# A change to a kernel

A Trainium2 kernel in raw Bass. Each change is traced through the code before it is run; then its result is given, and at the end why.

## The inputs

From the reference program:

~~~python
kernel_name = 'mk_conv_seq_d2_conv_nchw64_r2_2a6a9c'
~~~

The reference program's inputs, by name, type and shape:

~~~text
x: float32 [8, 32, 128, 128]
L0_conv_conv_w: float32 [72, 32]
L0_conv_bn_gamma: float32 [72]
L0_conv_bn_beta: float32 [72]
L0_conv_bn_mean: float32 [72]
L0_conv_bn_var: float32 [72]
L0_conv_lamb_l: float32 [32]
L0_conv_lamb_h: float32 [32]
L0_conv_inside_all: float32 [32, 1, 1]
L1_conv_w1: float32 [32, 32, 20, 20]
~~~

## The kernel

This version passes the check below. Parts that the changes do not touch are left out, as marked.

~~~python
from contextlib import ExitStack
import numpy as np
import concourse.bass as bass
from concourse import mybir
N, C, H = 8, 32, 128
MODES = 20
GROUPS, TAPS = 8, 9
J, Q, S = 4, 3, 2
SQ = S * Q
PLANE = SQ * MODES
HALFP = Q * MODES
HALF = 33
NW = 2 * HALF
NF = MODES + 1
TRIPLES = 12
BPAD = 32
REACH = 4
LOWER = 12
SLOTS = 12
EDGE = SLOTS - 1
LANES = MODES + 1
MAIN = EDGE * LANES
NTAB = MAIN + 9
FILTERS = GROUPS * TAPS
KROWS = 80
FREQ = ([2, 1, 0, 19, 18, 3, 4, 5, 15, 16, 17], [6, 7, 8, 12, 13, 14, 9, 10, 11, None, None])
FORWARD = ((2, -1), (5, 1), (0, 1), (6, 1))
MIRROR = ((2, 1), (10, -1), (5, -1), (8, -1))
DC_SLOT = 2
O_LT = 0
O_RU = O_LT + 2 * 64
O_BT = O_RU + 4 * 64
O_L = O_BT + N * N
O_EYE = O_L + 6 * 64
O_EX = O_EYE + 4 * C
O_TW = O_EX + J * PLANE
O_LH = O_TW + NW
O_TURN = O_LH + 3 * H
NC128 = O_TURN + S * Q * C
P_TAB = 0
P_OWN = 4 * NTAB
P_LH = P_OWN + 3 * C
P_BN = P_LH + 3 * C
NPAR = P_BN + 4
def frequency(s, j, q):
    a = min(Q * j + q, MODES // 2)
    return a if s == 0 else (MODES - a) % MODES
def column(s, b):
    return b if s == 0 else (MODES - b) % MODES
def channel_order():
    return np.array([2 * (g * 8 + t * 4 + i) + e for t in range(2) for g in range(2)
                     for e in range(2) for i in range(4)])
def gaussian():
    k = np.exp(-0.5 * np.arange(-REACH, REACH + 1, dtype=np.float32) ** 2)
    return (k / k.sum()).astype(np.float64)
def blur_matrix(n):
    k = gaussian()
    m = np.zeros((n, n))
    for o in range(n):
        for i in range(2 * REACH + 1):
            m[o, min(max(o + i - REACH, 0), n - 1)] += k[i]
    return m
def constants():
# ... lines 64 to 76 left out
    lt = np.tile(lt.reshape(H // 2, 2 * 64), (2, 1))
# ... lines 78 to 86 left out
    ru = np.tile(ru, (2, 1))
# ... lines 88 to 123 left out
        half, (at, step) = j // 2, FORWARD[j]
# ... lines 125 to 157 left out
    for b in range(MODES):
        tw[0, 0, b], tw[0, 1, b] = np.cos(th * h * b), -np.sin(th * h * (b + 1))
        tw[1, 0, b], tw[1, 1, b] = -np.sin(th * h * b), -np.cos(th * h * (b + 1))
    rows = blur_matrix(H)
    tw = (tw.reshape(128, H) @ rows.T)[:, kept] * (0.5 / (H * H))
    tw[:, HALF] = 0
# ... lines 164 to 171 left out
    wide[:, O_RU:O_BT] = ru
    wide[:, O_BT:O_L] = blur_matrix(N).T.reshape(1, -1)
    wide[:, O_L:O_EYE] = lsum
    wide[:, O_EYE:O_EX] = eye
# ... lines 176 to 178 left out
    for s in range(S):
        for q in range(Q):
            at = O_TURN + (s * Q + (q if s == 0 else Q - 1 - q)) * C
            wide[q * C:(q + 1) * C, at:at + C] = blur_matrix(C).T[:, order]
    narrow = np.zeros((KROWS, P_LH), np.float32)
    narrow[:, P_TAB:P_OWN] = tab.reshape(KROWS, -1)
    group = channel_order() // (C // GROUPS)
    narrow[:FILTERS, P_OWN:P_OWN + C] = (np.arange(FILTERS) // TAPS)[:, None] == group[None]
    narrow[FILTERS, P_OWN + C:P_OWN + 2 * C] = 1
    narrow[FILTERS + 1, P_OWN + 2 * C:P_LH] = -1
    return wide, narrow
def hartley_conv_kernel(nc, x, wide, narrow, conv_wt, mix_w, out):
    fp32 = mybir.dt.float32
    ALU = mybir.AluOpType
    ACT = mybir.ActivationFunctionType
    HC = C // 2
    RING = 3
    def view(ap, *dims):
        return bass.AP(tensor=ap.tensor, offset=ap.offset, ap=[ap.ap[0], *[list(d) for d in dims]])
    def from_(n, least):
        return not isinstance(n, int) or n >= least
    ctx = ExitStack()
    with ctx:
        def sb(name, shape):
            return ctx.enter_context(nc.sbuf_tensor(name, shape, fp32))
        def sem(name):
            return ctx.enter_context(nc.semaphore(name))
        x_ring = sb("x_ring", [128, RING, HC, 2, H])
        k_wide = sb("k_wide", [128, NC128])
        k_tab = sb("k_tab", [KROWS, NPAR])
        conv_sb = sb("conv_sb", [C, FILTERS])
        w_sb = sb("w_sb", [128, S * Q * MODES, C])
        y_sb = sb("y_sb", [128, 2, 8, 4, 32])
        spec = sb("spec", [128, 2, SLOTS, 32])
        prod = sb("prod", [128, 2, EDGE, LANES])
        edges = sb("edges", [128, 6, 32])
        edges_t = sb("edges_t", [128, 6, C])
        basis = sb("basis", [128, C])
        bn = sb("bn", [KROWS, 6])
        gain = sb("gain", [KROWS, 3, C])
        gmask = sb("gmask", [KROWS, C])
        lf = sb("lf", [96, 1])
        warm = sb("warm", [KROWS, 1])
        kb = sb("kb", [KROWS, C])
        parts = sb("parts", [128, 2, 2, HALFP])
        spread = sb("spread", [128, N, PLANE])
        acc = sb("acc", [128, N, PLANE])
        idle = sb("idle", [128, 256])
        mixin = sb("mixin", [128, HALFP, J, 3, N])
        mixed = sb("mixed", [Q * C, N, S * J, BPAD])
        modes = sb("modes", [128, 2, (C + 2) * NF + 1])
        cols = sb("cols", [128, 2, TRIPLES, NW])
        rows = sb("rows", [128, 2, C // 2, 2, H])
        ps = ctx.enter_context(nc.psum_tensor("ps", [128, 8, 512], fp32))
        tables_in, turn_in, filter_in, sums_in, rest_in = map(
            sem, ("tables_in", "turn_in", "filter_in", "sums_in", "rest_in"))
        weights_in = [sem(f"weights_in{i}") for i in range(2)]
        x_in = [sem(f"x_in{i}") for i in range(2 * RING)]
        idle_ready, cleared = sem("idle_ready"), sem("cleared")
        s1_done, y_out, s2_done, spec_out = map(sem, ("s1_done", "y_out", "s2_done", "spec_out"))
        setup, root_done, logit_done, lf_done, kb_done, coef_done = map(
            sem, ("setup", "root_done", "logit_done", "lf_done", "kb_done", "coef_done"))
        edge_done, edges_out, prod_done, basis_done, basis_out, sums_done, parts_done = map(
            sem, ("edge_done", "edges_out", "prod_done", "basis_done", "basis_out", "sums_done", "parts_done"))
        spread_done, acc_done, last_share = map(sem, ("spread_done", "acc_done", "last_share"))
        zeroed, mixin_dve, mixin_act, mix_done, mixed_act, mixed_dve = map(
            sem, ("zeroed", "mixin_dve", "mixin_act", "mix_done", "mixed_act", "mixed_dve"))
        gaps_zero, turned, modes_act, modes_dve, t_done, cols_act, cols_dve = map(
            sem, ("gaps_zero", "turned", "modes_act", "modes_dve", "t_done", "cols_act", "cols_dve"))
        f_done, rows_act, rows_dve = map(sem, ("f_done", "rows_act", "rows_dve"))
        out_done = [sem(f"out_done{i}") for i in range(2)]
        B_Z, B_COEF, B_SMALL = 4, 6, 7
        AT_LOGIT, AT_BASIS, AT_SUM = 0, 16, 64
        B_T, B_F = 3, (5, 6, 7)
        B_TURN, B_MIX = 1, 5
        def const(offset, *dims):
            return view(k_wide[:, offset:offset + 1], *dims)
        block = ctx.enter_context(nc.Block())
        CHUNKS = [(s, r, 6 if s == 0 else 5) for s in range(3) for r in range(2)]
        PLACED = (1, 1, 2, 2, 3, 3)
        ROUND = 3
        @block.sync
        def _(sp):
            by_pair = x.rearrange("n (i e) (k r) w -> n (e k) i (r w)", e=2, r=2)
            def load(n, g):
                u = n % RING
                if n >= RING:
                    sp.wait_ge(s1_done, 2 * (n - RING) + g + 1)
                sp.dma_start(x_ring[:, u, 8 * g:8 * g + 8, :, :].rearrange("p i r w -> p i (r w)"),
                             by_pair[n, :, 8 * g:8 * g + 8, :]).then_inc(x_in[2 * u + g], 16)
            load(0, 0)
            sp.dma_start(k_wide[:, O_RU:O_BT], wide[:, O_RU:O_BT]).then_inc(turn_in, 16)
            load(0, 1)
            load(1, 0)
            sp.dma_start(k_tab[:, :], narrow).then_inc(filter_in, 16)
            sp.dma_start(conv_sb[:, :], conv_wt).then_inc(filter_in, 16)
            load(1, 1)
            sp.dma_start(k_wide[:, O_BT:O_TW], wide[:, O_BT:O_TW]).then_inc(sums_in, 16)
            load(2, 0)
            load(2, 1)
            part = S * Q * MODES // 2
            for n in range(3, N):
                for g in range(2):
                    load(n, g)
                if n < 5:
                    cut = slice((n - 3) * part, (n - 2) * part)
                    sp.dma_start(w_sb[:, cut, :], mix_w[:, cut, :]).then_inc(weights_in[n - 3], 16)
                if n == 5:
                    sp.dma_start(k_wide[:, O_TW:], wide[:, O_TW:]).then_inc(rest_in, 16)
            to_pair = out.rearrange("n (k g) h w -> n k (g h w)", g=2).rearrange("n k (q e) -> n q k e", e=2 * H)
            def store(n, u):
                for s in range(3):
                    sp.wait_ge(rows_act, n * ROUND + PLACED[2 * s])
                    sp.wait_ge(rows_dve, n * ROUND + PLACED[2 * s])
                    pairs = to_pair[bass.ds(n, 1), :, s:HC:3, :].rearrange("a q k e -> q (a k) e")
                    sp.dma_start(pairs, rows[:, u, s:HC:3, :, :].rearrange("q k r w -> q k (r w)")
                                 ).then_inc(out_done[u], 16)
            for n in range(2):
                store(n, n)
            with sp.Fori(1, N // 2) as it:
                for u in range(2):
                    store(it * 2 + u, u)
            for u in range(2):
                sp.wait_ge(out_done[u], 48 * (N // 2))
        @block.tensor
        def _(pe):
            def keep_busy(count):
                for _ in range(count):
                    nc.tensor.matmul(ps[:, 0, 0:256], idle[:, 0:128], idle[:, :], start=True, stop=True)
            def stage1(n, g):
# ... lines 309 to 312 left out
                for r in range(2):
                    for e in range(2):
                        rows_in = slice(64 * e, 64 * e + 64)
                        for t in range(2):
                            last = nc.tensor.matmul(ps[64 * t:64 * t + 64, 2 * g + e, :],
                                                    k_wide[rows_in, O_LT + 64 * r:O_LT + 64 * r + 64],
                                                    x_ring[rows_in, u, 8 * g + 4 * t:8 * g + 4 * t + 4, r, :],
                                                    start=(r == 0), stop=(r == 1))
                last.then_inc(s1_done, 1)
            def stage2(n, g):
                if n == 0 and g == 0:
# ... lines 324 to 327 left out
                for block_w in range(4):
                    for t in range(2):
                        rows_in = slice(64 * t, 64 * t + 64)
                        for half in range(2):
                            last = nc.tensor.matmul(
# ... lines 333 to 335 left out
                                start=(block_w == 0), stop=(block_w == 3))
                last.then_inc(s2_done, 1)
            def logits(n):
                if n == 0:
                    pe.wait_ge(filter_in, 32)
                pe.wait_ge(spec_out, n + 1)
                if n > 0:
                    pe.wait_ge(parts_done, n)
                nc.tensor.matmul(ps[0:FILTERS, B_SMALL, AT_LOGIT:AT_LOGIT + 1], conv_sb[:, :],
                                 spec[0:C, n % 2, DC_SLOT, 0:1], start=True, stop=True).then_inc(logit_done, 1)
            def coefficients(n):
                pe.wait_ge(kb_done, n + 1)
                if n > 0:
                    pe.wait_ge(prod_done, n)
                for quad in range(4):
                    last = nc.tensor.matmul(ps[32 * quad:32 * quad + 32, B_COEF, 0:NTAB], kb[:, :],
                                            k_tab[:, P_TAB + quad * NTAB:P_TAB + (quad + 1) * NTAB],
                                            start=True, stop=True)
                last.then_inc(coef_done, 1)
            def edge_sums(n):
                if n == 0:
                    pe.wait_ge(sums_in, 16)
                pe.wait_ge(edges_out, n + 1)
                for k in range(3):
                    for side in range(2):
                        i = 3 * side + k
                        last = nc.tensor.matmul(ps[64 * side:64 * side + 64, B_SMALL, AT_BASIS:AT_BASIS + C],
                                                const(O_L + 64 * i, (1, 64)), edges_t[:, i, :],
                                                start=(k == 0), stop=(k == 2))
                last.then_inc(basis_done, 1)
            def mode_sums(n):
                pe.wait_ge(prod_done, n + 1)
                pe.wait_ge(basis_out, n + 1)
                u = n % 2
                def out_at(j, lo, hi):
                    return ps[32 * j:32 * j + 32, B_SMALL, AT_SUM + lo:AT_SUM + hi]
                def plus_minus(half, sign):
                    return const(O_EYE + (half * 2 + sign) * C, (1, C))
# ... lines 374 to 384 left out
                for j in range(J):
                    last = nc.tensor.matmul(out_at(j, 0, PLANE), basis[:, :], const(O_EX + j * PLANE, (1, PLANE)),
                                            start=False, stop=True)
                last.then_inc(sums_done, 1)
            pe.wait_ge(idle_ready, 1)
            keep_busy(6)
            pe.wait_ge(tables_in, 16)
            for n in range(N):
# ... lines 393 to 408 left out
            logits(N - 1)
            keep_busy(2)
            coefficients(N - 1)
            keep_busy(3)
            edge_sums(N - 1)
            mode_sums(N - 1)
            pe.wait_ge(rest_in, 16)
            keep_busy(8)
            for half in weights_in:
                pe.wait_ge(half, 16)
            pe.wait_ge(mixin_dve, 1)
            pe.wait_ge(mixin_act, 1)
            for b in range(MODES):
                for q in range(Q):
                    at = (b % 8) * 2 * J * N
                    for s in range(S):
                        last = nc.tensor.matmul(
                            view(ps[q * C:(q + 1) * C, B_MIX + b // 8, at:at + 1], (1, 2 * J * N)),
                            w_sb[:, (s * Q + q) * MODES + b, :],
                            mixin[:, q * MODES + b, :, 1 - s:3 - s, :], start=(s == 0), stop=(s == 1))
                if b % 8 == 7 or b == MODES - 1:
                    last.then_inc(mix_done, 1)
            def turn(n):
                if from_(n, 1):
                    pe.wait_ge(modes_act, n)
                    pe.wait_ge(modes_dve, n)
                for s in range(S):
                    for j in range(J):
                        here = [q for q in range(Q) if (Q * j + q <= MODES // 2 if s == 0
                                                        else 0 < Q * j + q < MODES // 2)]
                        a = Q * j + here[0] if s == 0 else MODES - (Q * j + here[-1])
                        first = here[0] if s == 0 else Q - 1 - here[-1]
                        size = len(here) * C
                        for quad in range(4):
                            to = a + quad % 2
                            bank, slot = (0, to) if to < LOWER else (1, to - LOWER)
                            last = nc.tensor.matmul(
                                ps[32 * quad:32 * quad + 32, B_TURN + bank, slot * C:slot * C + size],
                                mixed[:, n, s * J + j, :],
                                k_wide[0:Q * C, O_TURN + (s * Q + first) * C:O_TURN + (s * Q + first) * C + size],
                                start=True, stop=True)
                last.then_inc(turned, 1)
            def await_modes(n):
                pe.wait_ge(modes_act, n + 1)
                pe.wait_ge(modes_dve, n + 1)
                if from_(n, 1):
                    pe.wait_ge(cols_act, n)
                    pe.wait_ge(cols_dve, n)
            def to_columns(n, u):
                for t in range(TRIPLES):
                    first = t // 6 * HC + t % 6 * 3
                    for half in (slice(0, 64), slice(64, 128)):
                        last = nc.tensor.matmul(ps[half, B_T + t // 6, (t % 6) * NW:(t % 6 + 1) * NW],
                                                modes[half, u, first * NF:first * NF + 64],
                                                k_wide[half, O_TW:O_TW + NW], start=True, stop=True)
                    if t in (5, TRIPLES - 1):
                        last.then_inc(t_done, 1)
            def to_rows(n, u, part, next_columns=False):
                if part == 0:
                    pe.wait_ge(cols_act, n + 1)
                    pe.wait_ge(cols_dve, n + 1)
                for k in range(3 * part, 3 * part + 3):
                    s, r, nt = CHUNKS[k]
                    if k >= 3:
                        pe.wait_ge(rows_dve if k % 2 == 0 else rows_act, n * ROUND + PLACED[k - 3])
                    elif from_(n, 1):
                        pe.wait_ge(rows_dve if k % 2 == 0 else rows_act, (n - 1) * ROUND + PLACED[k + 3])
                    if k == 2 and next_columns:
                        await_modes(n + 1)
                    for g in range(2):
                        last = nc.tensor.matmul(ps[64 * g:64 * g + 64, B_F[k % 3], 0:nt * NW],
                                                const(O_LH + s * H + r * H // 2, (1, H // 2)),
                                                cols[:, u, 6 * g:6 * g + nt, :], start=True, stop=True)
                    last.then_inc(f_done, 1)
            keep_busy(2)
            pe.wait_ge(gaps_zero, 1)
            pe.wait_ge(mixed_dve, 1)
            pe.wait_ge(mixed_act, 1)
            turn(0)
            keep_busy(2)
            await_modes(0)
            to_columns(0, 0)
            turn(1)
            for n in range(N):
                to_rows(n, n % 2, 0, next_columns=n + 1 < N)
                if n + 1 < N:
                    to_columns(n + 1, (n + 1) % 2)
                if n + 2 < N:
                    turn(n + 2)
                to_rows(n, n % 2, 1)
        def place_modes(copy, bank, u):
            lo, size = (0, LOWER) if bank == 0 else (LOWER, NF - LOWER)
            return copy(view(modes[:, u, lo:lo + 1], (NF, C), (1, size)),
                        view(ps[:, B_TURN + bank, 0:1], (1, C), (C, size)))
        def place_rows(copy, k, u):
            s, r, nt = CHUNKS[k]
            return copy(view(rows[:, u, s, r, 0:1], (3 * 2 * H, nt), (H - HALF, 2), (1, HALF)),
                        view(ps[:, B_F[k % 3], 0:1], (NW, nt), (HALF, 2), (1, HALF)))
        def unmix(copy, bank):
            b0, nb = bank * 8, min(8, MODES - bank * 8)
            copy(view(mixed[:, 0, 0, b0:b0 + 1], (BPAD, J), (S * J * BPAD, N), (1, nb)),
                 view(ps[0:Q * C, B_MIX + bank, 0:1], (2 * N, J), (1, N), (2 * J * N, nb)))
            skip = 0
            if bank == 0:
                skip = 1
                copy(view(mixed[:, 0, J, 0:1], (BPAD, J), (S * J * BPAD, N)),
                     view(ps[0:Q * C, B_MIX, N:N + 1], (2 * N, J), (1, N)))
            first, at = MODES - b0 - skip, N + skip * 2 * J * N
            return copy(view(mixed[:, 0, J, first:first + 1], (BPAD, J), (S * J * BPAD, N), (-1, nb - skip)),
                        view(ps[0:Q * C, B_MIX + bank, at:at + 1], (2 * N, J), (1, N), (2 * J * N, nb - skip)))
        def place_parts(copy, j):
            part = slice(C * j, C * j + C)
            return copy(view(mixin[part, 0, j, 0, 0:1], (N, 2), (J * 3 * N, Q * MODES), (1, N)),
                        view(acc[part, 0, 0:1], (Q * MODES, 2), (1, Q * MODES), (PLANE, N)))
        def place_minus_odd(j):
            part = slice(C * j, C * j + C)
            return nc.scalar.mul(view(mixin[part, 0, j, 2, 0:1], (J * 3 * N, Q * MODES), (1, N)),
                                 view(acc[part, 0, 0:1], (1, Q * MODES), (PLANE, N)), -1.0)
        @block.scalar
        def _(act):
            act.dma_start(k_wide[:, O_LT:O_RU], wide[:, O_LT:O_RU]).then_inc(tables_in, 16)
            def filters(n):
                act.wait_ge(logit_done, n + 1)
                nc.scalar.activation(lf[0:FILTERS, :], ps[0:FILTERS, B_SMALL, AT_LOGIT:AT_LOGIT + 1], ACT.Tanh,
                                     bias=bn[0:FILTERS, 5:6], scale=bn[0:FILTERS, 4:5]).then_inc(lf_done, 1)
                act.wait_ge(lf_done, n + 1)
                if n > 0:
                    act.wait_ge(coef_done, n)
                nc.scalar.mul(kb[:, :], gmask[:, :], lf[0:KROWS, :]).then_inc(kb_done, 1)
            def keep_basis(n):
                act.wait_ge(basis_done, n + 1)
                if n > 0:
                    act.wait_ge(sums_done, n)
                nc.scalar.copy(basis[:, :], ps[:, B_SMALL, AT_BASIS:AT_BASIS + C]).then_inc(basis_out, 1)
            def keep_parts(n):
                act.wait_ge(sums_done, n + 1)
                if n > 1:
                    act.wait_ge(acc_done, n - 1)
                nc.scalar.copy(view(parts[:, n % 2, 0, 0:1], (1, PLANE)),
                               ps[:, B_SMALL, AT_SUM:AT_SUM + PLANE]).then_inc(parts_done, 1)
            act.wait_ge(setup, 1)
            nc.scalar.activation(bn[:, 1:2], bn[:, 0:1], ACT.Sqrt).then_inc(root_done, 1)
            act.wait_ge(root_done, 1)
            nc.scalar.activation(warm[:, :], bn[:, 1:2], ACT.Tanh)
            act.wait_ge(setup, 4)
            for n in range(N):
                if n > 0:
                    keep_basis(n - 1)
                    keep_parts(n - 1)
                filters(n)
            keep_basis(N - 1)
            keep_parts(N - 1)
            act.wait_ge(last_share, 1)
            act.wait_ge(zeroed, 2)
            for j in range(J):
                last = place_minus_odd(j)
            last.then_inc(mixin_act, 1)
            act.wait_ge(mix_done, 1)
            unmix(nc.scalar.copy, 0)
            act.wait_ge(mix_done, 3)
            unmix(nc.scalar.copy, 2).then_inc(mixed_act, 1)
            def modes_step(n, u):
                act.wait_ge(turned, n + 1)
                if from_(n, 2):
                    act.wait_ge(t_done, n * 2 - 2)
                place_modes(nc.scalar.copy, 0, u).then_inc(modes_act, 1)
            def cols_step(n, u):
                act.wait_ge(t_done, n * 2 + 1)
                nc.scalar.copy(cols[:, u, 0:6, :], ps[:, B_T, 0:6 * NW]).then_inc(cols_act, 1)
            def rows_step(n, u, it, chunks):
                if from_(it, 1) and chunks[0] < 3:
                    act.wait_ge(out_done[u], it * 48)
                for k in chunks:
                    act.wait_ge(f_done, n * 6 + k + 1)
                    place_rows(nc.scalar.copy, k, u).then_inc(
                        rows_act, 1)
            def write_step(n, u, it):
                rows_step(n, u, it, (0, 2))
                cols_step(n + 1, 1 - u)
                modes_step(n + 2, u)
                rows_step(n, u, it, (4,))
            modes_step(0, 0)
            cols_step(0, 0)
            modes_step(1, 1)
            for n in (0, 1):
                write_step(n, n, 0)
            with act.Fori(1, N // 2 - 1) as it:
                for u in range(2):
                    write_step(it * 2 + u, u, it)
            rows_step(N - 2, 0, N // 2 - 1, (0, 2))
            cols_step(N - 1, 1)
            rows_step(N - 2, 0, N // 2 - 1, (4,))
            rows_step(N - 1, 1, N // 2 - 1, (0, 2, 4))
        @block.vector
        def _(dve):
            tt = nc.vector.tensor_tensor
            nc.vector.memset(idle[:, :], 0.5).then_inc(idle_ready, 1)
            nc.vector.memset(lf[:, :], 1.0)
            nc.vector.memset(edges[:, :, :], 0.0).then_inc(cleared, 1)
            def turn_rows(n, g):
                dve.wait_ge(s1_done, 2 * n + g + 1)
                if n > 0:
                    dve.wait_ge(s2_done, 2 * (n - 1) + g + 1)
                nc.vector.transpose(view(y_sb[:, g, 0, 0, 0:1], (1, 1024)),
                                    view(ps[:, 2 * g, 0:1], (1, 1024))).then_inc(y_out, 1)
            def turn_columns(n):
                dve.wait_ge(s2_done, 2 * n + 2)
                if n > 1:
                    dve.wait_ge(prod_done, n - 1)
                nc.vector.transpose(view(spec[:, n % 2, 0, 0:1], (1, SLOTS * 32)),
                                    view(ps[:, B_Z, 0:1], (16, SLOTS), (512, 2), (1, 16))).then_inc(spec_out, 1)
            def products(n):
                u = n % 2
                dve.wait_ge(coef_done, n + 1)
                dve.wait_ge(spec_out, n + 1)
                if n > 0:
                    dve.wait_ge(edges_out, n)
                else:
                    dve.wait_ge(cleared, 1)
                tt(edges[:, 0:3, 0:LANES + 2], view(spec[:, u, EDGE, 0:1], (0, 3), (1, LANES + 2)),
                   view(ps[:, B_COEF, MAIN:MAIN + 1], (1, 3), (0, LANES + 2)), ALU.mult)
                tt(view(edges[:, 3, 0:1], (32, 3), (EDGE, 2), (1, EDGE)),
                   view(spec[:, u, 0, LANES:LANES + 1], (0, 3), (1, 2), (32, EDGE)),
                   view(ps[:, B_COEF, MAIN + 3:MAIN + 4], (1, 3), (3, 2), (0, EDGE)), ALU.mult).then_inc(edge_done, 1)
                dve.wait_ge(edge_done, n + 1)
                if n > 0:
                    dve.wait_ge(basis_done, n)
                nc.vector.transpose(view(edges_t[:, 0, 0:1], (1, 6 * 32)),
                                    view(edges[:, 0, 0:1], (1, 6 * 32))).then_inc(edges_out, 1)
                if n > 1:
                    dve.wait_ge(sums_done, n - 1)
                tt(prod[:, u, :, :], spec[:, u, 0:EDGE, 0:LANES],
                   view(ps[:, B_COEF, 0:1], (LANES, EDGE), (1, LANES)), ALU.mult).then_inc(prod_done, 1)
            turn_rows(0, 0)
            turn_rows(0, 1)
            dve.wait_ge(filter_in, 32)
            def bn_at(i):
                return k_tab[:, P_BN + i:P_BN + i + 1]
            def row_of(i):
                return k_tab[:, P_LH + i * C:P_LH + (i + 1) * C]
            def own(i):
                return k_tab[:, P_OWN + i * C:P_OWN + (i + 1) * C]
            nc.vector.tensor_scalar(bn[:, 0:1], bn_at(3), 1e-5, None, ALU.add).then_inc(setup, 1)
            nc.vector.scalar_tensor_tensor(gain[:, 0, :], row_of(2), 1.0, row_of(0), op0=ALU.add, op1=ALU.mult)
            tt(gain[:, 1, :], row_of(2), row_of(0), ALU.mult)
            nc.vector.scalar_tensor_tensor(gain[:, 2, :], row_of(1), 1.0, own(1), op0=ALU.add,
                                           op1=ALU.mult).then_inc(setup, 1)
            dve.wait_ge(setup, 2)
            tt(gain[:, 0, :], gain[:, 0, :], own(0), ALU.mult)
            tt(gain[:, 1, :], gain[:, 1, :], own(2), ALU.mult)
            dve.wait_ge(root_done, 1)
            nc.vector.reciprocal(bn[:, 2:3], bn[:, 1:2]).then_inc(setup, 1)
            dve.wait_ge(setup, 3)
            tt(bn[:, 3:4], bn[:, 2:3], bn_at(0), ALU.mult)
            tt(gmask[:, :], gain[:, 0, :], gain[:, 1, :], ALU.add).then_inc(cleared, 1)
            dve.wait_ge(cleared, 2)
            tt(gmask[:, :], gmask[:, :], gain[:, 2, :], ALU.add)
            nc.vector.tensor_scalar(bn[:, 4:5], bn[:, 3:4], 1.0 / (H * H), None, ALU.mult)
            tt(bn[:, 0:1], bn[:, 3:4], bn_at(2), ALU.mult).then_inc(cleared, 1)
            dve.wait_ge(cleared, 3)
            tt(bn[:, 5:6], bn_at(1), bn[:, 0:1], ALU.subtract).then_inc(setup, 1)
            for n in range(1, N):
                turn_rows(n, 0)
                turn_columns(n - 1)
                turn_rows(n, 1)
                products(n - 1)
            turn_columns(N - 1)
            products(N - 1)
            dve.wait_ge(acc_done, N - 1)
            dve.wait_ge(parts_done, N)
            share = blur_matrix(N)[:, N - 1]
            for k in np.flatnonzero(share):
                last = nc.vector.scalar_tensor_tensor(
                    acc[:, int(k), :], view(parts[:, 1, 0, 0:1], (1, PLANE)), float(share[k]), acc[:, int(k), :],
                    op0=ALU.mult, op1=ALU.add)
            last.then_inc(last_share, 1)
            dve.wait_ge(last_share, 1)
            dve.wait_ge(zeroed, 2)
            for j in range(J):
                last = place_parts(nc.vector.tensor_copy, j)
            last.then_inc(mixin_dve, 1)
            for quad in range(4):
                bank, slot = (1, NF - 1 - LOWER) if quad % 2 == 0 else (0, 0)
                last = nc.vector.memset(ps[32 * quad:32 * quad + 32, B_TURN + bank, slot * C:slot * C + C], 0.0)
            last.then_inc(gaps_zero, 1)
            dve.wait_ge(mix_done, 2)
            unmix(nc.vector.tensor_copy, 1).then_inc(mixed_dve, 1)
            def modes_step(n, u):
                dve.wait_ge(turned, n + 1)
                if from_(n, 2):
                    dve.wait_ge(t_done, n * 2 - 2)
                place_modes(nc.vector.tensor_copy, 1, u).then_inc(modes_dve, 1)
            def cols_step(n, u):
                dve.wait_ge(t_done, n * 2 + 2)
                nc.vector.tensor_copy(cols[:, u, 6:TRIPLES, :],
                                      ps[:, B_T + 1, 0:(TRIPLES - 6) * NW]).then_inc(cols_dve, 1)
            def rows_step(n, u, it, chunks):
                if from_(it, 1) and chunks[0] < 3:
                    dve.wait_ge(out_done[u], it * 48)
                for k in chunks:
                    dve.wait_ge(f_done, n * 6 + k + 1)
                    place_rows(nc.vector.tensor_copy, k, u).then_inc(
                        rows_dve, 1)
            def write_step(n, u, it):
                rows_step(n, u, it, (1,))
                cols_step(n + 1, 1 - u)
                modes_step(n + 2, u)
                rows_step(n, u, it, (3, 5))
            modes_step(0, 0)
            cols_step(0, 0)
            modes_step(1, 1)
            for n in (0, 1):
                write_step(n, n, 0)
            with dve.Fori(1, N // 2 - 1) as it:
                for u in range(2):
                    write_step(it * 2 + u, u, it)
            rows_step(N - 2, 0, N // 2 - 1, (1,))
            cols_step(N - 1, 1)
            rows_step(N - 2, 0, N // 2 - 1, (3, 5))
            rows_step(N - 1, 1, N // 2 - 1, (1, 3, 5))
        @block.gpsimd
        def _(pool):
            tt = nc.gpsimd.tensor_tensor
            nc.gpsimd.memset(mixin[:, :, :, :, :], 0.0)
            nc.gpsimd.memset(mixed[:, :, :, :], 0.0).then_inc(zeroed, 1)
            nc.gpsimd.memset(modes[:, :, :], 0.0)
            nc.gpsimd.memset(rows[:, :, :, :, :], 0.0).then_inc(zeroed, 1)
            pool.wait_ge(sums_in, 16)
            def spread_step(n):
                pool.wait_ge(parts_done, n + 1)
                lo = max(n - REACH, 0)
                src = view(parts[:, n % 2, 0, 0:1], (0, N - lo), (1, PLANE))
                weight = const(O_BT + n * N + lo, (1, N - lo), (0, PLANE))
                if n == 0:
                    tt(acc[:, :, :], src, weight, ALU.mult).then_inc(acc_done, 1)
                    return
                pool.wait_ge(acc_done, n)
                tt(spread[:, lo:, :], src, weight, ALU.mult).then_inc(spread_done, 1)
                pool.wait_ge(spread_done, n)
                tt(acc[:, lo:, :], acc[:, lo:, :], spread[:, lo:, :], ALU.add).then_inc(acc_done, 1)
            for n in range(N - 1):
                spread_step(n)
def kernel(**inputs):
    import concourse.bacc as bacc
    from concourse.bass_utils import run_bass_kernel_spmd
    wide, narrow = constants()
    order = channel_order()
    w1 = np.asarray(inputs["L1_conv_w1"])[order]
    a_at = np.array([[[frequency(s, j, q) for q in range(Q)] for s in range(S)] for j in range(J)])
    b_at = np.array([[column(s, b) for b in range(MODES)] for s in range(S)])
    mix_w = w1[:, :, a_at[:, :, :, None], b_at[None, :, None, :]]
    mix_w = mix_w.transpose(2, 0, 3, 4, 5, 1).reshape(J * C, S * Q * MODES, C)
    mix_w = np.ascontiguousarray(mix_w)
    def per_channel(a):
        return np.broadcast_to(np.asarray(a).reshape(C)[order], (KROWS, C))
    def per_filter(a):
        a = np.asarray(a).reshape(FILTERS, 1)
        return np.concatenate([a, a[:KROWS - FILTERS]], 0)
    narrow = np.concatenate(
        [narrow] + [per_channel(inputs[f"L0_conv_{k}"]) for k in ("lamb_l", "lamb_h", "inside_all")]
        + [per_filter(inputs[f"L0_conv_bn_{k}"]) for k in ("gamma", "beta", "mean", "var")], 1)
    arrays = {
        "x": np.ascontiguousarray(inputs["x"]),
        "wide": wide,
        "narrow": np.ascontiguousarray(narrow, dtype=np.float32),
        "conv_wt": np.ascontiguousarray(np.asarray(inputs["L0_conv_conv_w"]).T[order]),
        "mix_w": mix_w,
    }
    nc = bacc.Bacc("TRN2", target_bir_lowering=False, num_devices=1)
    args = [nc.dram_tensor(k, a.shape, mybir.dt.from_np(a.dtype), kind="ExternalInput").ap()
            for k, a in arrays.items()]
    out = nc.dram_tensor("out", (N, C, H, H), mybir.dt.float32, kind="ExternalOutput").ap()
    hartley_conv_kernel(nc, *args, out)
    result = run_bass_kernel_spmd(nc, [arrays], core_ids=[0])
    return result.results[0]["out"]
~~~

## The check

Each version is built for the chip and then run in the instruction-level simulator with its race detector on. The run must end, and the outputs must be finite and agree with the reference within bounds. A version can fail by a data race, a semaphore race, a deadlock, NaN or inf, wrong values, a read of memory that it has not written, or a refusal by the build. The simulator fills memory that was never written with NaN and refuses most reads of bytes that still belong to an earlier tile.

## Change 1, to the kernel above

~~~diff
--- before.py
+++ after.py
@@ -193,6 +193,11 @@
     ACT = mybir.ActivationFunctionType
     HC = C // 2
     RING = 3
+    EARLY = 6
+    NCOL = N + N - EARLY
+    PER_BANK = 512 // (2 * J * NCOL)
+    weight = blur_matrix(N)
+    shared_at = np.cumsum(np.count_nonzero(weight[:, EARLY:], axis=1)).tolist()
     def view(ap, *dims):
         return bass.AP(tensor=ap.tensor, offset=ap.offset, ap=[ap.ap[0], *[list(d) for d in dims]])
     def from_(n, least):
@@ -220,12 +225,12 @@
         lf = sb("lf", [96, 1])
         warm = sb("warm", [KROWS, 1])
         kb = sb("kb", [KROWS, C])
-        parts = sb("parts", [128, 2, 2, HALFP])
+        parts = sb("parts", [128, 2, 3, HALFP])
         spread = sb("spread", [128, N, PLANE])
         acc = sb("acc", [128, N, PLANE])
         idle = sb("idle", [128, 256])
-        mixin = sb("mixin", [128, HALFP, J, 3, N])
-        mixed = sb("mixed", [Q * C, N, S * J, BPAD])
+        mixin = sb("mixin", [128, HALFP, J, 3, NCOL])
+        mixed = sb("mixed", [Q * C, NCOL, S * J, BPAD])
         modes = sb("modes", [128, 2, (C + 2) * NF + 1])
         cols = sb("cols", [128, 2, TRIPLES, NW])
         rows = sb("rows", [128, 2, C // 2, 2, H])
@@ -240,7 +245,8 @@
             sem, ("setup", "root_done", "logit_done", "lf_done", "kb_done", "coef_done"))
         edge_done, edges_out, prod_done, basis_done, basis_out, sums_done, parts_done = map(
             sem, ("edge_done", "edges_out", "prod_done", "basis_done", "basis_out", "sums_done", "parts_done"))
-        spread_done, acc_done, last_share = map(sem, ("spread_done", "acc_done", "last_share"))
+        spread_done, acc_done, placed, placed_act, placed_dve, share_step = map(
+            sem, ("spread_done", "acc_done", "placed", "placed_act", "placed_dve", "share_step"))
         zeroed, mixin_dve, mixin_act, mix_done, mixed_act, mixed_dve = map(
             sem, ("zeroed", "mixin_dve", "mixin_act", "mix_done", "mixed_act", "mixed_dve"))
         gaps_zero, turned, modes_act, modes_dve, t_done, cols_act, cols_dve = map(
@@ -250,7 +256,7 @@
         B_Z, B_COEF, B_SMALL = 4, 6, 7
         AT_LOGIT, AT_BASIS, AT_SUM = 0, 16, 64
         B_T, B_F = 3, (5, 6, 7)
-        B_TURN, B_MIX = 1, 5
+        B_TURN, B_MIX = 1, (0, 5, 6, 7)
         def const(offset, *dims):
             return view(k_wide[:, offset:offset + 1], *dims)
         block = ctx.enter_context(nc.Block())
@@ -418,17 +424,22 @@
                 pe.wait_ge(half, 16)
             pe.wait_ge(mixin_dve, 1)
             pe.wait_ge(mixin_act, 1)
+            pe.wait_ge(placed, N - EARLY)
+            pe.wait_ge(placed_dve, 1)
+            pe.wait_ge(placed_act, 1)
             for b in range(MODES):
+                at = (b % PER_BANK) * 2 * J * NCOL
                 for q in range(Q):
-                    at = (b % 8) * 2 * J * N
                     for s in range(S):
                         last = nc.tensor.matmul(
-                            view(ps[q * C:(q + 1) * C, B_MIX + b // 8, at:at + 1], (1, 2 * J * N)),
+                            view(ps[q * C:(q + 1) * C, B_MIX[b // PER_BANK], at:at + 1], (1, 2 * J * NCOL)),
                             w_sb[:, (s * Q + q) * MODES + b, :],
                             mixin[:, q * MODES + b, :, 1 - s:3 - s, :], start=(s == 0), stop=(s == 1))
-                if b % 8 == 7 or b == MODES - 1:
+                if b % PER_BANK == PER_BANK - 1 or b == MODES - 1:
                     last.then_inc(mix_done, 1)
             def turn(n):
+                if shared_at[n] > 0:
+                    pe.wait_ge(share_step, shared_at[n])
                 if from_(n, 1):
                     pe.wait_ge(modes_act, n)
                     pe.wait_ge(modes_dve, n)
@@ -482,8 +493,8 @@
                     last.then_inc(f_done, 1)
             keep_busy(2)
             pe.wait_ge(gaps_zero, 1)
-            pe.wait_ge(mixed_dve, 1)
-            pe.wait_ge(mixed_act, 1)
+            pe.wait_ge(mixed_dve, 2)
+            pe.wait_ge(mixed_act, 2)
             turn(0)
             keep_busy(2)
             await_modes(0)
@@ -505,25 +516,31 @@
             return copy(view(rows[:, u, s, r, 0:1], (3 * 2 * H, nt), (H - HALF, 2), (1, HALF)),
                         view(ps[:, B_F[k % 3], 0:1], (NW, nt), (HALF, 2), (1, HALF)))
         def unmix(copy, bank):
-            b0, nb = bank * 8, min(8, MODES - bank * 8)
-            copy(view(mixed[:, 0, 0, b0:b0 + 1], (BPAD, J), (S * J * BPAD, N), (1, nb)),
-                 view(ps[0:Q * C, B_MIX + bank, 0:1], (2 * N, J), (1, N), (2 * J * N, nb)))
+            b0, nb = bank * PER_BANK, min(PER_BANK, MODES - bank * PER_BANK)
+            step = 2 * J * NCOL
+            copy(view(mixed[:, 0, 0, b0:b0 + 1], (BPAD, J), (S * J * BPAD, NCOL), (1, nb)),
+                 view(ps[0:Q * C, B_MIX[bank], 0:1], (2 * NCOL, J), (1, NCOL), (step, nb)))
             skip = 0
             if bank == 0:
                 skip = 1
-                copy(view(mixed[:, 0, J, 0:1], (BPAD, J), (S * J * BPAD, N)),
-                     view(ps[0:Q * C, B_MIX, N:N + 1], (2 * N, J), (1, N)))
-            first, at = MODES - b0 - skip, N + skip * 2 * J * N
-            return copy(view(mixed[:, 0, J, first:first + 1], (BPAD, J), (S * J * BPAD, N), (-1, nb - skip)),
-                        view(ps[0:Q * C, B_MIX + bank, at:at + 1], (2 * N, J), (1, N), (2 * J * N, nb - skip)))
-        def place_parts(copy, j):
+                copy(view(mixed[:, 0, J, 0:1], (BPAD, J), (S * J * BPAD, NCOL)),
+                     view(ps[0:Q * C, B_MIX[bank], NCOL:NCOL + 1], (2 * NCOL, J), (1, NCOL)))
+            first, at = MODES - b0 - skip, NCOL + skip * step
+            return copy(view(mixed[:, 0, J, first:first + 1], (BPAD, J), (S * J * BPAD, NCOL), (-1, nb - skip)),
+                        view(ps[0:Q * C, B_MIX[bank], at:at + 1], (2 * NCOL, J), (1, NCOL), (step, nb - skip)))
+        def place_sums(j):
             part = slice(C * j, C * j + C)
-            return copy(view(mixin[part, 0, j, 0, 0:1], (N, 2), (J * 3 * N, Q * MODES), (1, N)),
-                        view(acc[part, 0, 0:1], (Q * MODES, 2), (1, Q * MODES), (PLANE, N)))
+            return nc.vector.tensor_copy(
+                view(mixin[part, 0, j, 0, 0:1], (NCOL, 2), (J * 3 * NCOL, Q * MODES), (1, N)),
+                view(acc[part, 0, 0:1], (Q * MODES, 2), (1, Q * MODES), (PLANE, N)))
         def place_minus_odd(j):
             part = slice(C * j, C * j + C)
-            return nc.scalar.mul(view(mixin[part, 0, j, 2, 0:1], (J * 3 * N, Q * MODES), (1, N)),
+            return nc.scalar.mul(view(mixin[part, 0, j, 2, 0:1], (J * 3 * NCOL, Q * MODES), (1, N)),
                                  view(acc[part, 0, 0:1], (1, Q * MODES), (PLANE, N)), -1.0)
+        def place_raw(copy, n, j):
+            part, at = slice(C * j, C * j + C), N + n - EARLY
+            return copy(view(mixin[part, 0, j, 0, at:at + 1], (NCOL, 3), (J * 3 * NCOL, HALFP)),
+                        parts[part, n % 2, :, :])
         @block.scalar
         def _(act):
             act.dma_start(k_wide[:, O_LT:O_RU], wide[:, O_LT:O_RU]).then_inc(tables_in, 16)
@@ -542,10 +559,15 @@
                 nc.scalar.copy(basis[:, :], ps[:, B_SMALL, AT_BASIS:AT_BASIS + C]).then_inc(basis_out, 1)
             def keep_parts(n):
                 act.wait_ge(sums_done, n + 1)
-                if n > 1:
-                    act.wait_ge(acc_done, n - 1)
-                nc.scalar.copy(view(parts[:, n % 2, 0, 0:1], (1, PLANE)),
-                               ps[:, B_SMALL, AT_SUM:AT_SUM + PLANE]).then_inc(parts_done, 1)
+                if 1 < n:
+                    act.wait_ge(acc_done, min(n - 1, EARLY))
+                if n - 2 >= EARLY:
+                    act.wait_ge(placed, n - 1 - EARLY)
+                done = nc.scalar.copy(view(parts[:, n % 2, 0, 0:1], (1, PLANE)),
+                                      ps[:, B_SMALL, AT_SUM:AT_SUM + PLANE])
+                if n >= EARLY:
+                    done = nc.scalar.mul(parts[:, n % 2, 2, :], ps[:, B_SMALL, AT_SUM:AT_SUM + HALFP], -1.0)
+                done.then_inc(parts_done, 1)
             act.wait_ge(setup, 1)
             nc.scalar.activation(bn[:, 1:2], bn[:, 0:1], ACT.Sqrt).then_inc(root_done, 1)
             act.wait_ge(root_done, 1)
@@ -554,19 +576,23 @@
             for n in range(N):
                 if n > 0:
                     keep_basis(n - 1)
+                    if n == N - 1:
+                        act.wait_ge(acc_done, EARLY)
+                        act.wait_ge(zeroed, 2)
+                        place_minus_odd(0)
                     keep_parts(n - 1)
                 filters(n)
+            place_minus_odd(1)
+            place_minus_odd(2)
             keep_basis(N - 1)
+            place_minus_odd(3).then_inc(mixin_act, 1)
             keep_parts(N - 1)
-            act.wait_ge(last_share, 1)
-            act.wait_ge(zeroed, 2)
-            for j in range(J):
-                last = place_minus_odd(j)
-            last.then_inc(mixin_act, 1)
-            act.wait_ge(mix_done, 1)
-            unmix(nc.scalar.copy, 0)
-            act.wait_ge(mix_done, 3)
-            unmix(nc.scalar.copy, 2).then_inc(mixed_act, 1)
+            act.wait_ge(parts_done, N)
+            place_raw(nc.scalar.copy, N - 1, 0)
+            place_raw(nc.scalar.copy, N - 1, 1).then_inc(placed_act, 1)
+            for i in range(2):
+                act.wait_ge(mix_done, 2 * i + 1)
+                unmix(nc.scalar.copy, 2 * i).then_inc(mixed_act, 1)
             def modes_step(n, u):
                 act.wait_ge(turned, n + 1)
                 if from_(n, 2):
@@ -673,26 +699,34 @@
                 turn_rows(n, 1)
                 products(n - 1)
             turn_columns(N - 1)
+            dve.wait_ge(acc_done, EARLY)
+            dve.wait_ge(zeroed, 2)
+            place_sums(0)
+            place_sums(1)
             products(N - 1)
-            dve.wait_ge(acc_done, N - 1)
+            place_sums(2)
+            place_sums(3).then_inc(mixin_dve, 1)
             dve.wait_ge(parts_done, N)
-            share = blur_matrix(N)[:, N - 1]
-            for k in np.flatnonzero(share):
-                last = nc.vector.scalar_tensor_tensor(
-                    acc[:, int(k), :], view(parts[:, 1, 0, 0:1], (1, PLANE)), float(share[k]), acc[:, int(k), :],
-                    op0=ALU.mult, op1=ALU.add)
-            last.then_inc(last_share, 1)
-            dve.wait_ge(last_share, 1)
-            dve.wait_ge(zeroed, 2)
-            for j in range(J):
-                last = place_parts(nc.vector.tensor_copy, j)
-            last.then_inc(mixin_dve, 1)
+            place_raw(nc.vector.tensor_copy, N - 1, 2).then_inc(placed_dve, 1)
             for quad in range(4):
                 bank, slot = (1, NF - 1 - LOWER) if quad % 2 == 0 else (0, 0)
                 last = nc.vector.memset(ps[32 * quad:32 * quad + 32, B_TURN + bank, slot * C:slot * C + C], 0.0)
             last.then_inc(gaps_zero, 1)
-            dve.wait_ge(mix_done, 2)
-            unmix(nc.vector.tensor_copy, 1).then_inc(mixed_dve, 1)
+            for i in range(2):
+                dve.wait_ge(mix_done, 2 * i + 2)
+                unmix(nc.vector.tensor_copy, 2 * i + 1).then_inc(mixed_dve, 1)
+            dve.wait_ge(mixed_dve, 2)
+            dve.wait_ge(mixed_act, 2)
+            steps = [0]
+            def add_shares(n):
+                for k in range(EARLY, N):
+                    if weight[n, k]:
+                        if steps[0]:
+                            dve.wait_ge(share_step, steps[0])
+                        steps[0] += 1
+                        nc.vector.scalar_tensor_tensor(
+                            mixed[:, n, :, 0:MODES], mixed[:, N + k - EARLY, :, 0:MODES], float(weight[n, k]),
+                            mixed[:, n, :, 0:MODES], op0=ALU.mult, op1=ALU.add).then_inc(share_step, 1)
             def modes_step(n, u):
                 dve.wait_ge(turned, n + 1)
                 if from_(n, 2):
@@ -709,23 +743,21 @@
                     dve.wait_ge(f_done, n * 6 + k + 1)
                     place_rows(nc.vector.tensor_copy, k, u).then_inc(
                         rows_dve, 1)
-            def write_step(n, u, it):
-                rows_step(n, u, it, (1,))
-                cols_step(n + 1, 1 - u)
-                modes_step(n + 2, u)
-                rows_step(n, u, it, (3, 5))
+            add_shares(0)
+            add_shares(1)
             modes_step(0, 0)
             cols_step(0, 0)
+            add_shares(2)
             modes_step(1, 1)
-            for n in (0, 1):
-                write_step(n, n, 0)
-            with dve.Fori(1, N // 2 - 1) as it:
-                for u in range(2):
-                    write_step(it * 2 + u, u, it)
-            rows_step(N - 2, 0, N // 2 - 1, (1,))
-            cols_step(N - 1, 1)
-            rows_step(N - 2, 0, N // 2 - 1, (3, 5))
-            rows_step(N - 1, 1, N // 2 - 1, (1, 3, 5))
+            for n in range(N):
+                rows_step(n, n % 2, n // 2, (1,))
+                if n + 1 < N:
+                    cols_step(n + 1, (n + 1) % 2)
+                if n + 3 < N:
+                    add_shares(n + 3)
+                if n + 2 < N:
+                    modes_step(n + 2, n % 2)
+                rows_step(n, n % 2, n // 2, (3, 5))
         @block.gpsimd
         def _(pool):
             tt = nc.gpsimd.tensor_tensor
@@ -746,8 +778,14 @@
                 tt(spread[:, lo:, :], src, weight, ALU.mult).then_inc(spread_done, 1)
                 pool.wait_ge(spread_done, n)
                 tt(acc[:, lo:, :], acc[:, lo:, :], spread[:, lo:, :], ALU.add).then_inc(acc_done, 1)
-            for n in range(N - 1):
+            for n in range(EARLY):
                 spread_step(n)
+            pool.wait_ge(zeroed, 2)
+            for n in range(EARLY, N):
+                pool.wait_ge(parts_done, n + 1)
+                for j in (range(J) if n < N - 1 else (J - 1,)):
+                    last = place_raw(nc.gpsimd.tensor_copy, n, j)
+                last.then_inc(placed, 1)
 def kernel(**inputs):
     import concourse.bacc as bacc
     from concourse.bass_utils import run_bass_kernel_spmd
~~~

### Trace

1. The hunks, in order.
- Names: EARLY=6, NCOL=8+2=10, PER_BANK=512//(2\*4\*10)=6, `weight`, `shared_at`.
- Buffers: `parts` to [128,2,3,60], `mixin` innermost 8 to 10, `mixed` 8 to 10 columns.
- Semaphores: `last_share` goes; `placed`, `placed_act`, `placed_dve`, `share_step` come.
- `B_MIX` goes from 5 (banks 5, 6, 7) to `(0, 5, 6, 7)`.
- PE mix: three more waits, 80 columns per b, `mix_done` per 6 b; `turn` waits on `share_step`; `mixed_dve`/`mixed_act` now need 2.
- Helpers: `unmix` per new bank; `place_sums`, `place_raw` added.
- ACT: `keep_parts` writes a negated third row; `place_minus_odd` is spread out; two raw copies; two unmixes.
- DVE: sums placed early, one raw copy, two unmixes, `add_shares`, write loop unrolled.
- Pool: six spread steps, then raw copies.

2. Space. Growth per partition: `parts` 480, `mixin` 5760, `mixed` 1536, together 7776 bytes. The largest tensors (`x_ring` 49152, `rows` 32768, `mixin` 28800, `w_sb` 15360) and all the others bring the new total to about 184.6 thousand bytes. The Trainium skill (SBUF page) gives about 208 KiB usable, so it fits. The matmul output is 80 columns at offsets up to 400, ending at 480, within one 512-column bank.

3. Arithmetic. Is the late share linear and complete? `acc` receives planes 0..5. Planes 6 and 7 go raw into columns 8 and 9 (`at = N + n - EARLY`). Channel mixing is linear, so adding `weight[n,k]` times column 8 or 9 afterwards is the same sum. `place_raw` sends parts rows 0, 1, 2 to mixin rows 0, 1, 2; row 2 is the negated first half, as in `place_minus_odd`. This agrees.

4. `unmix` indices. Bank 0: b 0..5, mirrored with skip=1 to 19..15. Bank index 1: b0=6, first=14. Index 2: b0=12, first=8. Index 3: b0=18, nb=2, first=2, writing 2 and 1. All 20 positions are covered. `mix_done` reaches 1, 2, 3, 4 at b=5, 11, 17, 19; ACT waits 1 and 3, DVE waits 2 and 4. This matches.

5. Reuse of `parts`. keep_parts(5) waits `acc_done` 4, keep_parts(6) waits 5, keep_parts(7) waits min(6,6)=6. Slot 1 was last read by spread_step(5), whose end is `acc_done` 6. The `placed` wait needs n-2>=6 and never occurs; none is needed, since slots 0 and 1 are not rewritten after n=6 and 7. The `parts_done` increment sits on the later `mul` of ACT's FIFO queue, behind the copy.

6. `mixin` writers. Column 8 is written by Pool for all j. Column 9 is written by ACT for j 0,1, DVE for j 2, Pool for j 3. ACT and DVE wait `zeroed` 2 first, and Pool waits it too. PE waits `placed` 2, `placed_dve`, `placed_act`, `mixin_dve`, `mixin_act`. `acc` is read after `acc_done` 6 and is not written afterwards. Closed.

7. Could the moved waits deadlock? DVE waits `acc_done` 6 after turn_columns(7). That needs keep_parts(5), which ACT issues before filters(6); products(6), already finished on DVE, needed filters(6) through `coef_done` 7. So the count is reachable. ACT's wait at n=7 follows keep_parts(5) too.

8. Share counts. k=6 reaches outputs 2..7 and k=7 reaches 3..7, so `shared_at` = 0,0,1,3,5,7,9,11. DVE issues add_shares(2) before modes_step(1), and add_shares(n+3) before modes_step(n+2). PE's turn(2) needs 1, already issued; turn(3) needs 3, issued in trip 0; turn(7) needs 11, issued in trip 4. No cycle. Each in-place update waits for the preceding `share_step`, and the first waits for both unmixers at 2. While turn(2) reads `mixed[:, 2]`, DVE writes `mixed[:, 3]`, which is disjoint.

9. PSUM before the mix. Bank 5 was read by turn_columns(7), covered by `spec_out` 8 in logits(7). Bank 6 was read by products(7), covered by `prod_done` 8 in mode_sums(7). Bank 7 was read by keep_parts(7), covered by `placed_act`. Bank 0 was read by turn_rows(7,0); stage2's wait for `y_out` is in omitted lines, so nothing is claimed from it.

10. PSUM after the mix. Who else touches bank 0? `keep_busy` writes it: `nc.tensor.matmul(ps[:, 0, 0:256], idle[:, 0:128], idle[:, :], start=True, stop=True)`. Its calls before the mix precede it on PE, where matmuls complete in order. After the mix loop the code reads `keep_busy(2)` and only then `pe.wait_ge(gaps_zero, 1)`, `pe.wait_ge(mixed_dve, 2)`, `pe.wait_ge(mixed_act, 2)`. Bank 0 now holds the products for b 0..5 in columns 0..479 on partitions 0..95.

11. Is the reader of bank 0 ordered before that `keep_busy(2)`? The reader is ACT's `unmix(nc.scalar.copy, 0)`, released by `mix_done` 1 after b=5. Its three copies read `ps[0:Q * C, B_MIX[bank], ...]` with B_MIX[0]=0. PE then issues b 6..19, 84 matmuls, and goes straight into `keep_busy(2)`. None of those has a wait, and `mixed_act` is awaited only afterwards. Only elapsed time separates ACT's reads from PE's writes to columns 0..255.

12. Could another chain order them? The PE waits ahead of the mix (`placed`, `placed_dve`, `placed_act`, the weights) all precede `mix_done` 1, so they cannot cover reads that start after it. `gaps_zero` comes from DVE, does not depend on unmix 0, and comes later as well. No chain exists. With the former banks 5..7, bank 0 was scratch, so the same call harmed nothing. The PSUM page of the Trainium skill adds that a TensorE write and a ScalarE read on one bank and quadrant at once collide, so this is both overwritten data and a bank conflict.

13. The later `keep_busy(2)` after turn(0) follows the `mixed_act` 2 wait and is safe. to_rows writes banks 5, 6, 7 after both unmix waits. Turn and columns use banks 1 to 4. The DVE memsets touch banks 1 and 2, not the mix banks.

14. Weighing. Counts, shapes, indices and space hold. One fault stands: PE's `keep_busy(2)` overwrites bank 0 with nothing ordering it after ACT's unmix of that bank. It is unordered on every schedule. By timing, the reads probably finish during the 84 matmuls, so the values may well be right, but a race detector that judges by ordering should report it. Forecast: a data race on PSUM bank 0.

Verdict before the run: it fails with a data race (chance of passing: 7 in 100).

### Result

The version failed with a data race.

~~~text
PsumBankConflict: PSUM bank conflict (core 0): PE WRITE(ps) and the earlier Activation READ(ps) both use PSUM bank 0, partitions 0-31, and nothing orders them: the earlier instruction is Activation instruction #46 and engine PE is only synchronized with Activation instructions through #43.
Prior Instruction I-1803 : ACT TensorCopy out=[dt.float32@mixed_set+147:[[2560, 96], [32, 4], [256, 10], [-1, 5]]] in=[dt.float32@ps_set+90:[[4096, 96], [20, 4], [1, 10], [80, 5]]]  update:S[mixed_act]++1
Current Instruction I-1035 :  PE Matmult out=[dt.float32@ps_set:[[4096, 128], [1, 256]]] in=[dt.float32@idle_set:[[256, 128], [1, 256]], dt.float32@idle_set:[[256, 128], [1, 128]]] start_tensor_calc=True stop_tensor_calc=True tile_size=(128, 128) tile_position=(0, 0) 
  Fi
~~~

## Trying a fix

Step 11 found this. Offset 90, step 80 and count 5 mark Activation #46 as the last `unmix(nc.scalar.copy, 0)` copy; PE knows Activation only through #43. `mixed_act` 1 must precede this `keep_busy(2)`; waiting there keeps both the new bank and the filler matmuls.

~~~diff
--- before.py
+++ after.py
@@ -492,4 +492,5 @@
                                                 cols[:, u, 6 * g:6 * g + nt, :], start=True, stop=True)
                     last.then_inc(f_done, 1)
+            pe.wait_ge(mixed_act, 1)
             keep_busy(2)
             pe.wait_ge(gaps_zero, 1)
~~~

The count 1 comes from the last of the three bank 0 copies, so PE's writes follow all of them. ACT needs only `mix_done` 1 and, for its second unmix, 3, both already issued, so no cycle arises. The second `mixed_act` increment follows the first on the same engine, so the new wait should not race. No space changes. The remaining risk is a second fault hidden by the early stop; the printed waits suggest none. Chance of passing: 88 in 100.

The patched version passed the check.

The run confirms that the order through `mixed_act` 1 is enough for the check; the patched version was not run on a chip. The patch cures the fault and keeps the new bank and the filler. It gives up the overlap of that `keep_busy(2)` with ACT's unmix of bank 0. Moving the call behind `pe.wait_ge(mixed_act, 2)` would also supply the order.

## Why change 1 failed

Two engines that use one bank and quadrant need an order; the Trainium skill's PSUM page asks for a semaphore guard by bank × quadrant. Before the change the mix results lay in banks 5, 6 and 7, so this call met no live data.

On a chip the accesses would be equally unordered. An overlap would raise `PSUM_COLLISION` and return wrong data, and an earlier write would destroy sums.

The trace in hindsight. The forecast was right. Steps 10 to 12 decided it: the second use of bank 0, the PE write ahead of the `mixed_act` wait, and no other chain.

Step 2 is false in three numbers. "1536" for `mixed` should be 2 × 8 × 32 × 4 = 2048, so "together 7776 bytes" should be 8288. "about 184.6 thousand bytes" should be 187,208. The fit under 208 KiB stands.

The counts in steps 4 and 8 hold: `mix_done` 1 to 4 and `shared_at` 0,0,1,3,5,7,9,11.

Step 9 left the earlier bank 0 reads open because of omitted stage2 lines. The patched version keeps the new bank tuple, sums and share waits, and its pass settles those doubts for the checker. The trace named no second fault, and none showed.

To carry over. When a change moves live results into a PSUM bank that served as scratch, find every filler write to that bank and check that each one after the results is ordered after every read of them, through a wait or a chain of waits; standing just before such a wait is not enough.
